# A change to a kernel

A Trainium2 kernel in raw Bass. Each change is traced through the code before it is run; then its result is given, and at the end why.

## The inputs

The reference program's inputs, by name, type and shape:

~~~text
L0_attn_x: float32 [4, 512, 256]
L0_attn_wq: float32 [256, 256]
L0_attn_wk: float32 [64, 256]
L0_attn_wv: float32 [64, 256]
L0_attn_wo: float32 [256, 256]
L0_ffn_SU_ug: float32 [256]
L0_ffn_SU_dp: float32 [1024]
L0_ffn_Wscale_ug: float32 [2048]
L0_ffn_Wscale_dp: float32 [256]
L0_ffn_W_up: float32 [1024, 256]
L0_ffn_W_gate: float32 [1024, 256]
L0_ffn_W_down: float32 [256, 1024]
L1_attn_weight_qkv: float32 [768, 256]
L1_attn_weight_out: float32 [256, 256]
L1_ffn_gate_weight: float32 [64, 256]
L1_ffn_e_score_correction_bias: float32 [64]
L1_ffn_gate_proj: float32 [64, 176, 256]
L1_ffn_up_proj: float32 [64, 176, 256]
L1_ffn_down_proj: float32 [64, 256, 176]
~~~

## The kernel

This version passes the check below. Parts that the changes do not touch are left out, as marked.

~~~python
import numpy as np
from contextlib import ExitStack
import concourse.bass as bass
from concourse import mybir
F32 = mybir.dt.float32
BF16 = mybir.dt.bfloat16
FP16 = mybir.dt.float16
U32 = mybir.dt.uint32
I32 = mybir.dt.int32
ALU = mybir.AluOpType
ACT = mybir.ActivationFunctionType
AX = mybir.AxisListType
P = 128
B, T, D = 4, 512, 256
TOK = B * T
NT = TOK // P
TPB = T // P
KD = D // P
# ... lines 19 to 33 left out
NE, TOPK, NG, TOPG = 64, 8, 8, 4
EPG = NE // NG
INTER1 = 176
HI1 = INTER1 // 2
RSCALE = 2.5
NBLK = (TOK * TOPK + NE * P) // P
BPN = 48
# ... lines 41 to 51 stand in the diff
def sbuf(ctx, nc, name, shape, dt=F32):
    return ctx.enter_context(nc.sbuf_tensor(name, shape, dt))
def psum(ctx, nc, name, shape, dt=F32):
    return ctx.enter_context(nc.psum_tensor(name, shape, dt))
def sems(ctx, nc, *names):
    return [ctx.enter_context(nc.semaphore(n)) for n in names]
def prime(eng, *semaphores):
    for s in semaphores:
        eng.sem_inc(s, 1)
def apart(eng, sem):
    eng.sem_inc(sem, 1)
class Chain:
    def __init__(self, eng, sem):
        self.eng, self.sem, self.base, self.n = eng, sem, 0, 0
    def did(self, ins):
        ins.then_inc(self.sem, 1)
        self.n += 1
    def last(self):
        self.eng.wait_ge(self.sem, self.base + self.n)
    def step(self, ins):
        self.did(ins)
        self.last()
    def enter(self, i, per):
        self.start = self.n
        self.base = i * per
    def leave(self, count, per):
        assert self.n - self.start == per, (self.n - self.start, per)
        self.base, self.n = 0, self.start + count * per
def layer0_dense(nc, t, x_sb, v_pad):
    ctx = ExitStack()
    with ctx:
        ident = sbuf(ctx, nc, "a_ident", [P, P])
# ... lines 84 to 111 left out
        sg = sbuf(ctx, nc, "a_sg", [P, 2, T])
        hT = sbuf(ctx, nc, "a_hT", [P, NI0, T])
        ps_gu = psum(ctx, nc, "a_ps_gu", [P, 4, 512])
# ... lines 115 to 117 left out
        (const_in, had_in, wgu_in, wd_in, wqkv_in, scale_in, dve_step, pool_step, had_ready, had_copied,
         down_had, down_copied, var_ready, std_ready, xn_ready, xT_ready, xT_copied,
         qkv_ready, qkv_copied, parts_ready, partsT_ready, partsT_copied, stored, gu_ready,
         silu_ready, h_ready, down_ready, added, w_ready, v_clear) = sems(
# ... lines 122 to 126 left out
        x_in = sems(ctx, nc, *(f"a_x_in{b}" for b in range(B)))
        block = ctx.enter_context(nc.Block())
        @block.sync
        def _(sp):
            prime(sp, stored)
            sp.dma_start(had[:, :, :], t["had"]).then_inc(had_in, 16)
            for m, name in enumerate(("w_gateT", "w_upT")):
                sp.dma_start(w_raw[:, :, m, :],
                             t[name].rearrange("(k p) i -> p k i", p=P)).then_inc(wgu_in, 16)
            sp.dma_start(wd_raw[:, :, :], t["w_downT"].rearrange("(j p) d -> p j d", p=P))\
              .then_inc(wd_in, 16)
            with sp.Fori(0, B) as n:
                sp.wait_ge(partsT_copied, 1 + (n + 1) * TPB)
                sp.dma_start(t["qk_parts"][bass.ds(n, 1)].rearrange("b m p s -> p (b m) s"),
                             stage[:, :, :]).then_inc(stored, 16)
            sp.wait_ge(stored, 1 + B * 16)
        @block.gpsimd
        def _(pool):
            pool.memset(v_pad[:, :, :, :], 0.0).then_inc(v_clear, 1)
            pool.wait_ge(v_clear, 1)
            pool.memset(v_pad[:, :, :, HD:HD + 1], 1.0).then_inc(v_clear, 1)
            ch = Chain(pool, pool_step)
            pool.wait_ge(down_copied, 1)
            src, dst = wd_a, wd_b
            for h in (1, 2, 4):
                a = src[:, :, :].rearrange("p (u r h) d -> p u r (h d)", r=2, h=h)
                o = dst[:, :, :].rearrange("p (u r h) d -> p u r (h d)", r=2, h=h)
                ch.did(nc.gpsimd.tensor_tensor(o[:, :, 0, :], a[:, :, 0, :], a[:, :, 1, :], ALU.add))
                ch.step(nc.gpsimd.tensor_tensor(o[:, :, 1, :], a[:, :, 0, :], a[:, :, 1, :], ALU.subtract))
                src, dst = dst, src
            pool.wait_ge(scale_in, 64)
            for j in range(NI0):
                ch.did(nc.gpsimd.tensor_scalar(dst[:, j, :], src[:, j, :], su_dp[:, j:j + 1], None,
                                               ALU.mult))
            ch.last()
            scale = ws_dp[:, :].rearrange("p (a d) -> p a d", a=1).to_broadcast([P, NI0, D])
            nc.gpsimd.tensor_tensor(w_down[:, :, :], dst[:, :, :], scale, ALU.mult).then_inc(w_ready, 1)
        @block.scalar
        def _(act):
# ... lines 166 to 173 left out
            for b in range(B):
                act.dma_start(x_sb[:, TPB * b:TPB * (b + 1), :],
                              t["x"][T * b:T * (b + 1), :].rearrange("(i p) d -> p i d", p=P))\
                   .then_inc(x_in[b], 16)
            act.dma_start(ident[:, :], t["ident"]).then_inc(const_in, 16)
# ... lines 179 to 184 left out
            for m in range(KD):
                for w in range(2):
                    for c in range(2):
                        s = (m * 2 + w) * 2 + c
                        act.wait_ge(had_ready, s + 1)
                        nc.scalar.activation(w_gu[:, m, w, c * 512:(c + 1) * 512], ps_gu[:, s % 4, :],
                                             ACT.Copy, scale=su_ug[:, m:m + 1]).then_inc(had_copied, 1)
# ... lines 192 to 194 left out
            nc.scalar.activation(wd_a[:, :, :].rearrange("p (c a) d -> p c (a d)", c=4),
                                 ps_gu[:, :, :], ACT.Copy).then_inc(down_copied, 1)
            act.wait_ge(v_clear, 2)
            with act.Fori(0, B) as n:
                act.wait_ge(gu_ready, 1 + n * NI0)
                for i in range(TPB):
                    act.wait_ge(xT_ready, 1 + n * TPB + i + 1)
                    nc.scalar.activation(xnT[:, :, i * P:(i + 1) * P],
                                         ps_x[:, i % 2, 0:D].rearrange("p (k c) -> p k c", k=KD),
                                         ACT.Copy).then_inc(xT_copied, 1)
                act.wait_ge(parts_ready, 1 + n * TPB * 2)
                for i in range(TPB):
                    act.wait_ge(qkv_ready, n * TPB + i + 1)
                    nc.scalar.activation(qk[:, i, :], ps_qkv[:, 0:QK], ACT.Copy).then_inc(qkv_copied, 1)
# ... lines 209 to 216 left out
                for i in range(NI0):
# ... lines 218 to 222 left out
                    nc.scalar.activation(sg[:, i % 2, :], ps_gu[:, 2 * (i % 2), :], ACT.Silu,
                                         scale=ws_ug[:, 1, i:i + 1]).then_inc(silu_ready, 1)
# ... lines 225 to 229 left out
        def _(dve):
# ... lines 231 to 244 left out
            PER = TPB * 10
            with dve.Fori(0, B) as n:
# ... lines 247 to 284 left out
                def gate(i):
                    dve.wait_ge(silu_ready, n * NI0 + i + 1)
                    if i == 0:
                        dve.wait_ge(down_ready, 1 + n * TPB)
                    nc.vector.scalar_tensor_tensor(hT[:, i, :], ps_gu[:, 2 * (i % 2) + 1, :],
                                                   ws_ug[:, 0, i:i + 1], sg[:, i % 2, :],
                                                   ALU.mult, ALU.mult).then_inc(h_ready, 1)
# ... lines 292 to 306 left out
        def _(pe):
# ... lines 308 to 381 left out
def layer0_attention(nc, t, v_pad, yn):
    ctx = ExitStack()
    with ctx:
        ident = sbuf(ctx, nc, "b_ident", [P, P])
# ... lines 386 to 401 left out
        ps_y = psum(ctx, nc, "b_ps_y", [P, 512])
# ... lines 403 to 410 left out
        block = ctx.enter_context(nc.Block())
# ... lines 412 to 416 left out
        def _(sp):
            sp.dma_start(mask[:, :], t["mask"]).then_inc(mask_in, 16)
            def load_k(b):
# ... lines 420 to 423 left out
                for i in range(NP_):
                    for j in range(NP_):
                        r = (i * NP_ + j) * HD
                        slot, row = ((6, 0), (7, 0), (7, 64))[j]
# ... lines 428 to 466 left out
        def _(act):
            prime(act, exp_done, y_copied)
            for b in range(B):
                with act.Fori(0, REP) as h:
                    hi = h + b * REP
                    def copy_y(G):
                        act.wait_ge(pv_done, 1 + hi * 2 + G + 1)
                        act.wait_ge(yT_ready, 1 + hi * 2)
                        nc.scalar.activation(y_raw[:, G, :], ps_y[:, :], ACT.Copy).then_inc(y_copied, 1)
                    act.wait_ge(pv_done, 1 + hi * 2)
                    for g in range(HKV):
                        gi = hi * HKV + g
                        for u in range(3):
                            act.wait_ge(st_ready, gi * 3 + u + 1)
                            n = UCOL[u + 1] - UCOL[u]
                            nc.scalar.activation(probs[:, g, UCOL[u]:UCOL[u + 1]], ps_e[:, u, 0:n],
                                                 ACT.Exp, scale=SCALE0).then_inc(exp_done, 1)
                        if g == 6:
                            copy_y(0)
                    copy_y(1)
        @block.vector
        def _(dve):
# ... lines 489 to 552 left out
        def _(pe):
            prime(pe, pv_done, yT_ready)
            for ph in range(B + 1):
# ... lines 556 to 630 left out
                if ph < B:
# ... lines 632 to 636 left out
                    nc.tensor.transpose(ps_t[:, 0, :], rowmax[:, :, :, :].rearrange("p g r a -> p (g r a)"),
                                        ident[:, :]).then_inc(mT_ready, 1)
def layer1_front(nc, t, x_sb, yn, qkv1, logits):
    ctx = ExitStack()
    with ctx:
        ident = sbuf(ctx, nc, "c_ident", [P, P])
# ... lines 643 to 648 left out
        xT = sbuf(ctx, nc, "c_xT", [P, 2, KD, P])
# ... lines 650 to 656 left out
        ps_xT = psum(ctx, nc, "c_ps_xT", [P, 512])
        ps_r = psum(ctx, nc, "c_ps_r", [P, 512])
        ps_qkv = psum(ctx, nc, "c_ps_qkv", [P, 2, 2, 512])
        (w_in, step, y_ready, yT_ready, yT_copied, o_ready, var_ready, std_ready, xn_ready,
         xn_stored, xT_ready, xT_copied, r_ready, r_copied, qkv_ready, qkv_copied, waits) = sems(
            ctx, nc, *("c_" + s for s in (
                "w_in step y_ready yT_ready yT_copied o_ready var_ready std_ready xn_ready "
                "xn_stored xT_ready xT_copied r_ready r_copied qkv_ready qkv_copied waits").split()))
        block = ctx.enter_context(nc.Block())
# ... lines 666 to 674 left out
        def _(sp):
            prime(sp, xn_stored)
            sp.dma_start(ident[:, :], t["ident"]).then_inc(w_in, 16)
            for w, name in ((w_o, "woT"), (w_r, "routerT"), (w_qkv, "w_qkv1T")):
                sp.dma_start(w[:, :, :], t[name].rearrange("(k p) i -> p k i", p=P)).then_inc(w_in, 16)
            def store(n, r, more):
                sp.wait_ge(xn_ready, n + 1)
                sp.dma_start(t["rows"][0:TOK].rearrange("(n p) d -> n p d", p=P)[bass.ds(n, 1), :, 0:D]
                             .rearrange("a p d -> p (a d)"), xn[:, r, :])\
                  .then_inc(xn_stored, 16)
            tiles(sp, store)
            sp.wait_ge(xn_stored, 1 + NT * 16)
        @block.gpsimd
        def _(pool):
            def copy(n, r, more):
                pool.wait_ge(yT_ready, 1 + (n + (r - 1) if r else n))
                nc.gpsimd.tensor_copy(y_cur[:, r, :], tile_of(yn, n)).then_inc(y_ready, 1)
            tiles(pool, copy)
        @block.scalar
        def _(act):
            prime(act, yT_copied, xT_copied, r_copied, qkv_copied)
            def copy_yT(n, r):
                act.wait_ge(yT_ready, 1 + n + 1)
                nc.scalar.activation(yT[:, r], ps_yT[:, 0:D].rearrange("p (k c) -> p k c", k=KD),
                                     ACT.Copy).then_inc(yT_copied, 1)
# ... lines 700 to 705 left out
            def tile(n, r, more):
                act.wait_ge(xT_ready, 1 + n + 1)
                nc.scalar.activation(xT[:, r], ps_xT[:, 0:D].rearrange("p (k c) -> p k c", k=KD),
                                     ACT.Copy).then_inc(xT_copied, 1)
# ... lines 710 to 714 left out
                nc.scalar.activation(tile_of(logits, n), ps_r[:, 0:NE], ACT.Copy).then_inc(r_copied, 1)
                act.wait_ge(qkv_ready, n + 1)
                nc.scalar.activation(tile_of(qkv1, n).rearrange("p (a c) -> p a c", a=2),
                                     ps_qkv[:, r, :, 0:384], ACT.Copy).then_inc(qkv_copied, 1)
            tiles(act, tile)
        @block.vector
        def _(dve):
            prime(dve, var_ready)
            ch = Chain(dve, step)
            def tile(n, r):
                dve.wait_ge(o_ready, n + 1)
                x = tile_of(x_sb, n)
                ch.step(nc.vector.tensor_tensor(x, x, ps_o[:, 0:D], ALU.add))
                apart(dve, waits)
                ch.step(nc.vector.bn_stats(stats[:, :], x))
                apart(dve, waits)
                ch.step(nc.vector.bn_aggr(mv[:, :], stats[:, :]))
                nc.vector.tensor_scalar(var[:, :], mv[:, 1:2], EPS, None, ALU.add).then_inc(var_ready, 1)
                dve.wait_ge(std_ready, n + 1)
                ch.step(nc.vector.reciprocal(rstd[:, :], std[:, :]))
                dve.wait_ge(xT_ready, 1 + (n - 1 if r else n))
                dve.wait_ge(xn_stored, 1 + ((n - 1 if r else n) * 16))
                nc.vector.tensor_scalar(xn[:, r, :], x, mv[:, 0:1], rstd[:, :],
                                        ALU.subtract, ALU.mult).then_inc(xn_ready, 1)
# ... lines 739 to 744 left out
        def _(pe):
            prime(pe, yT_ready, xT_ready)
            pe.wait_ge(w_in, 64)
            def transpose_y(n, r):
                pe.wait_ge(y_ready, n + 1)
                pe.wait_ge(yT_copied, 1 + n)
# ... lines 751 to 754 left out
            def output(n, r):
                pe.wait_ge(yT_copied, 1 + n + 1)
# ... lines 757 to 760 left out
                ins.then_inc(o_ready, 1)
# ... lines 762 to 764 left out
            def tile(n, r, more):
# ... lines 766 to 768 left out
                pe.wait_ge(xT_copied, 1 + n)
# ... lines 770 to 772 left out
                ins.then_inc(xT_ready, 1)
                if more == 2:
                    transpose_y(n + 2, r)
                pe.wait_ge(xT_copied, 1 + n + 1)
# ... lines 777 to 782 left out
                for c in range(2):
                    for k in range(KD):
                        ins = nc.tensor.matmul(ps_qkv[:, r, c, 0:384], xT[:, r, k, :],
                                               w_qkv[:, k, c * 384:(c + 1) * 384],
# ... lines 787 to 793 stand in the diff
        sums = sbuf(ctx, nc, "d_sums", [P, 2, P], BF16)
        order = sbuf(ctx, nc, "d_order", [P, 2, NG, NG])
        bias = sbuf(ctx, nc, "d_bias", [P, NE])
        tok_id = sbuf(ctx, nc, "d_tok_id", [P, NT])
# ... lines 798 to 808 stand in the diff
        tb = sbuf(ctx, nc, "d_tb", [P, NT * NE])
        hi = sbuf(ctx, nc, "d_hi", [P, NT * NG, 4])
# ... lines 811 to 822 left out
        pos = sbuf(ctx, nc, "d_pos", [P, 2, NT * 8])
# ... lines 824 to 826 left out
        oh_b = sbuf(ctx, nc, "d_oh_b", [P, NOH, NLOAD], FP16)
        ps_cum = psum(ctx, nc, "d_ps_cum", [P, 2, 512])
        ps_tot = psum(ctx, nc, "d_ps_tot", [P, 512])
        ps_inv = psum(ctx, nc, "d_ps_inv", [P, 512])
        (bias_in, const_in, step, sig_done, sel_ready, cum_ready, pos_ready, oh_ready, oh_ready_pool, oh_used, be_ready, be_out,
         be_in, w_ready, w_out, zeroed, cleared) = sems(
            ctx, nc, *("d_" + s for s in (
# ... lines 834 to 846 stand in the diff
            sp.dma_start(sums[:, :, :], t["sums"]).then_inc(const_in, 16)
            sp.dma_start(order[:, :, :, :].rearrange("p a g h -> p (a g h)"),
                         t["order"].partition_broadcast(P)).then_inc(const_in, 16)
            sp.dma_start(tok_id[:, :], t["tok_id"]).then_inc(const_in, 16)
            sp.dma_start(iota[:, :], t["iota"].partition_broadcast(P)).then_inc(const_in, 16)
# ... lines 852 to 861 stand in the diff
            sp.wait_ge(be_ready, 1)
            sp.dma_start(t["blocks"].rearrange("(c p) -> p c", p=P), be_i[:, :],
# ... lines 864 to 867 left out
            sp.dma_start(block_expert[:, :], t["blocks"].rearrange("(a c) -> a c", a=1))\
              .then_inc(be_in, 16)
# ... lines 870 to 876 stand in the diff
            pool.wait_ge(const_in, 6 * 16)
            pool.wait_ge(pos_ready, 1)
            for j in range(POOL - 1, NT * 8, POOL):
                one_hots(pool, nc.gpsimd, j, oh_ready_pool)
        @block.scalar
        def _(act):
            nc.scalar.activation(sc[:, :, :], logits[:, :, :], ACT.Sigmoid).then_inc(sig_done, 1)
        @block.vector
        def _(dve):
            ch = Chain(dve, step)
            V = nc.vector
            def tt(out, a, b, op):
                ch.step(V.tensor_tensor(out, a, b, op))
# ... lines 890 to 916 left out
            for x, y in ((ta, 0), (tb, 1)):
                x4 = x[:, :].rearrange("p (n g) -> p n g", g=NG * NG)
# ... lines 919 to 938 left out
            tt(w[:, :, :], sc[:, :, :], sel[:, :, :], ALU.mult)
            ch.step(V.tensor_reduce(wsum[:, :], w[:, :, :], AX.X, ALU.add))
            ch.step(V.tensor_scalar(wsum[:, :], wsum[:, :], 1e-20, None, ALU.add))
            ch.step(V.reciprocal(wsum[:, :], wsum[:, :]))
            ch.step(V.tensor_scalar(wsum[:, :], wsum[:, :], RSCALE, None, ALU.mult))
            V.tensor_tensor(w[:, :, :], w[:, :, :],
                            wsum[:, :].rearrange("p (n a) -> p n a", a=1).to_broadcast([P, NT, NE]),
                            ALU.mult).then_inc(w_ready, 1)
            dve.wait_ge(cum_ready, 1)
            ch.step(V.tensor_scalar(nb[:, 0, :], ps_tot[:, 0:NE], (P - 1) / 2, 1.0 / P, ALU.add, ALU.mult))
            ch.step(V.tensor_scalar(nb[:, 0, :], nb[:, 0, :], 2.0 ** 23, None, ALU.add))
            ch.step(V.tensor_scalar(nb[:, 0, :], nb[:, 0, :], -2.0 ** 23, 1.0, ALU.add, ALU.max))
            src = 0
            for k in range(6):
                a, b = nb[:, src, :], nb[:, 1 + k % 2, :]
                ch.did(V.tensor_copy(b[:, 0:1 << k], a[:, 0:1 << k]))
# ... lines 955 to 974 left out
            ch.did(V.tensor_scalar(pos_i[:, 0, :], slot_i[:, :], P - 1, None, ALU.bitwise_and))
            ch.step(V.tensor_scalar(pos_i[:, 1, :], slot_i[:, :], 7, None, ALU.logical_shift_right))
            V.tensor_copy(pos[:, :, :], pos_i[:, :, :]).then_inc(pos_ready, 1)
            dve.wait_ge(pos_ready, 1)
            for j in range(NT * 8):
# ... lines 980 to 989 stand in the diff
            pe.wait_ge(sel_ready, 1)
            half = NT // 2
            for a in range(2):
                nc.tensor.matmul(ps_cum[:, a, :], sums[:, 0, :],
                                 selb[:, a * half:(a + 1) * half, :].rearrange("p n e -> p (n e)"),
                                 start=True, stop=False, skip_group_check=True)
                last = (a + 1) * half - 1
# ... lines 997 to 1007 left out
            for j in range(NT * 8):
                if j % POOL == POOL - 1:
                    pe.wait_ge(oh_ready_pool, 2 * (j // POOL + 1))
                else:
# ... lines 1012 to 1021 stand in the diff
        w_o = sbuf(ctx, nc, "e_w_o", [P, KD, D])
# ... lines 1023 to 1034 stand in the diff
        e1 = sbuf(ctx, nc, "e_e1", [P, PAIRS, H1])
        mx = sbuf(ctx, nc, "e_mx", [P, H1])
        y1 = sbuf(ctx, nc, "e_y1", [P, D])
        yT = sbuf(ctx, nc, "e_yT", [P, KD, P])
        ps_xT = psum(ctx, nc, "e_ps_xT", [P, 512])
        ps_gu = psum(ctx, nc, "e_ps_gu", [P, 2, 512])
        ps_hT = psum(ctx, nc, "e_ps_hT", [P, 512])
        ps_y = psum(ctx, nc, "e_ps_y", [P, 512])
        ps_yT = psum(ctx, nc, "e_ps_yT", [P, 512])
# ... lines 1044 to 1072 stand in the diff
            sp.dma_start(iota[:, :], t["iota_f"].partition_broadcast(P)).then_inc(const_in, 16)
            sp.dma_start(w_o[:, :, :], t["wo1T"].rearrange("(k p) i -> p k i", p=P))\
              .then_inc(const_in, 16)
            def landed(e):
                sp.wait_ge(w_in[e % NW], (e // NW + 1) * 32)
                sp.sem_inc(w_ready, 1)
            for e in range(NE):
# ... lines 1080 to 1086 stand in the diff
                             t["e_down"][e].rearrange("p k d -> p (k d)")).then_inc(w_in[s], 16)
                if e:
                    landed(e - 1)
# ... lines 1090 to 1182 stand in the diff
                if k == 1:
                    ch.step(V.tensor_reduce(s.rearrange("p m h -> p (m h)"),
                                            prod[:, 0:m, :].rearrange("p m (h d) -> p (m h) d", d=DH1),
                                            AX.X, ALU.add))
# ... lines 1187 to 1200 left out
                if k == 7:
                    ch.step(V.tensor_tensor(
# ... lines 1203 to 1205 left out
                        .to_broadcast([P, m, H1, DH1]), ALU.mult))
                if k == 8:
                    V.tensor_reduce(y1[:, :], prod[:, 0:m, :].rearrange("p m d -> p d m"),
# ... lines 1209 to 1282 stand in the diff
                        ins = nc.tensor.transpose(ps_yT[:, a * P:(a + 1) * P],
                                                  y1[:, a * P:(a + 1) * P], ident[:, :])
                    ins.then_inc(yT_ready, 1)
                if k == 10:
                    pe.wait_ge(yT_copied, n * B + l + 1)
                    for a in range(KD):
# ... lines 1289 to 1328 stand in the diff
    with ctx:
        x_sb = sbuf(ctx, nc, "x_sb", [P, NT, D])
        yn = sbuf(ctx, nc, "yn", [P, NT, D])
        with nc.sbuf_tensor("v_pad", [P, NT, HKV, VW], F32) as v_pad:
            layer0_dense(nc, t, x_sb, v_pad)
# ... lines 1334 to 1346 stand in the diff
    h = np.array([[1.0]])
    while h.shape[0] < P:
        h = np.block([[h, h], [h, -h]])
    c["had"] = np.stack([h / 16, -h / 16, h / 32], axis=1).astype(np.float32)
    c["ident"] = np.eye(P, dtype=np.float32)
    causal = np.where(np.arange(P)[None, :] > np.arange(P)[:, None], -3e38, 0.0)
    c["mask"] = np.concatenate([np.zeros((P, T - P)), causal], axis=1).astype(np.float32)
    c["causal"] = causal.T.astype(np.dtype("bfloat16"))
    before = np.arange(P)[:, None] < np.arange(P)[None, :]
    c["sums"] = np.stack([before, np.ones((P, P))], axis=1).astype(np.dtype("bfloat16"))
# ... lines 1357 to 1364 stand in the diff
    pad = np.zeros((2, SROWS - MROW, T))
    pad[1, 0:NP_] = 1.0
    c["pad"] = pad.astype(np.dtype("bfloat16"))
    c["identb"] = np.eye(P).astype(np.dtype("bfloat16"))
    theta = (1.0 / 10000.0 ** (np.arange(0, HD, 2, dtype=np.float32) / HD)).astype(np.float32)
# ... lines 1370 to 1408 left out
~~~

## The check

Each version is built for the chip and then run in the instruction-level simulator with its race detector on. The run must end, and the outputs must be finite and agree with the reference within bounds. A version can fail by a data race, a semaphore race, a deadlock, NaN or inf, wrong values, a read of memory that it has not written, or a refusal by the build. The simulator fills memory that was never written with NaN and refuses most reads of bytes that still belong to an earlier tile.

## Change 1, to the kernel above

~~~diff
--- before.py
+++ after.py
@@ -41,11 +41,11 @@
 assert NBLK == TPB * BPN
 NLOAD = NBLK + 4
 ROW = D + NE
+PAD0 = 8
 SCRATCH = {
     "qk_parts": ((B, NP_ * 2 + 2, P, T), BF16),
-    "rows": ((TOK + P, ROW), F32),
-    "sums_a": ((TOK + P, D), F32),
-    "sums_b": ((TOK + P, D), F32),
+    "rows": ((TOK + PAD0 + P, ROW), F32),
+    "y8": (((TOK + PAD0 + P) * TOPK, D), F32),
     "blocks": ((2 * P,), I32),
     "blocks_f": ((2 * P,), F32),
 }
@@ -787,7 +787,7 @@
                                                start=(k == 0), stop=(k == KD - 1))
                 ins.then_inc(qkv_ready, 1)
             tiles(pe, tile)
-def layer1_routing(nc, t, logits, block_expert, expert_f, inv, last):
+def layer1_routing(nc, t, logits, block_expert, expert_f, inv, dst, last):
     ctx = ExitStack()
     with ctx:
         NOH, POOL = 10, 5
@@ -798,11 +798,15 @@
         iota = sbuf(ctx, nc, "d_iota", [P, NLOAD], FP16)
         blk_id = sbuf(ctx, nc, "d_blk_id", [P, 2])
         pad_id = sbuf(ctx, nc, "d_pad_id", [P, 1])
-        zeros = sbuf(ctx, nc, "d_zeros", [P, TOK * D // P])
+        zeros = sbuf(ctx, nc, "d_zeros", [P, ROW])
         val = sbuf(ctx, nc, "d_val", [P, NT, NE])
         v8 = sbuf(ctx, nc, "d_v8", [P, NT, 8])
         w = sbuf(ctx, nc, "d_w", [P, NT, NE])
         is_pad = sbuf(ctx, nc, "d_is_pad", [P, NLOAD])
+        code = sbuf(ctx, nc, "d_code", [P, NLOAD])
+        token = sbuf(ctx, nc, "d_token", [P, NLOAD], I32)
+        rank = sbuf(ctx, nc, "d_rank", [P, NLOAD], I32)
+        inv_f = sbuf(ctx, nc, "d_inv_f", [P, NLOAD])
         sc = sbuf(ctx, nc, "d_sc", [P, NT, NE])
         s4 = sbuf(ctx, nc, "d_s4", [P, NT, NE])
         ta = sbuf(ctx, nc, "d_ta", [P, NT * NE])
@@ -834,13 +838,16 @@
                 "bias_in const_in step sig_done sel_ready cum_ready pos_ready oh_ready oh_ready_pool oh_used be_ready be_out "
                 "be_in w_ready w_out zeroed cleared").split()))
         block = ctx.enter_context(nc.Block())
+        def slot_code(j):
+            i, k = j // 8, j % 8
+            return 2.0 ** (2 * k + i // (NT // 2) - 7)
         def one_hots(eng, E, j, ready):
             if j >= NOH:
                 eng.wait_ge(oh_used, j - NOH + 1)
             E.tensor_scalar(oh_p[:, j % NOH, :], iota[:, 0:P], pos[:, 0, j:j + 1],
                             tok_id[:, j // 8:j // 8 + 1], ALU.is_equal, ALU.mult).then_inc(ready, 1)
-            E.tensor_scalar(oh_b[:, j % NOH, :], iota[:, :], pos[:, 1, j:j + 1], None,
-                            ALU.is_equal).then_inc(ready, 1)
+            E.tensor_scalar(oh_b[:, j % NOH, :], iota[:, :], pos[:, 1, j:j + 1], slot_code(j),
+                            ALU.is_equal, ALU.mult).then_inc(ready, 1)
         @block.sync
         def _(sp):
             sp.dma_start(bias[:, :], t["router_bias"].partition_broadcast(P)).then_inc(bias_in, 16)
@@ -852,10 +859,8 @@
             sp.dma_start(blk_id[:, :], t["blk_id"]).then_inc(const_in, 16)
             sp.dma_start(pad_id[:, :], t["pad_id"]).then_inc(const_in, 16)
             sp.wait_ge(zeroed, 1)
-            for name in ("sums_a", "sums_b"):
-                sp.dma_start(t[name][0:TOK].rearrange("(p a) d -> p (a d)", p=P), zeros[:, :])\
-                  .then_inc(cleared, 16)
-            sp.dma_start(t["rows"][TOK:TOK + P, :], zeros[:, 0:ROW]).then_inc(cleared, 16)
+            sp.dma_start(t["rows"][TOK:TOK + P, :], zeros[:, :]).then_inc(cleared, 16)
+            sp.dma_start(t["rows"][TOK + P:TOK + P + PAD0, :], zeros[0:PAD0, :]).then_inc(cleared, 16)
             sp.wait_ge(w_ready, 1)
             sp.dma_start(t["rows"][0:TOK, D:ROW].rearrange("(n p) e -> p n e", p=P), w[:, :, :])\
               .then_inc(w_out, 16)
@@ -870,7 +875,7 @@
             sp.dma_start(expert_f[:, :], t["blocks_f"].partition_broadcast(P)).then_inc(be_in, 16)
             sp.wait_ge(be_in, 32)
             sp.wait_ge(w_out, 16)
-            sp.wait_ge(cleared, 48)
+            sp.wait_ge(cleared, 32)
         @block.gpsimd
         def _(pool):
             pool.memset(zeros[:, :], 0.0).then_inc(zeroed, 1)
@@ -980,10 +985,17 @@
                 if j % POOL != POOL - 1:
                     one_hots(dve, V, j, oh_ready)
             dve.wait_ge(oh_used, NT * 8)
-            ch.step(V.tensor_scalar(is_pad[:, :], ps_inv[:, 0:NLOAD], 0.0, pad_id[:, :],
-                                    ALU.is_equal, ALU.mult))
-            ch.step(V.scalar_tensor_tensor(inv[:, :], ps_inv[:, 0:NLOAD], -1.0, is_pad[:, :],
-                                           ALU.add, ALU.add))
+            ch.did(V.tensor_scalar(is_pad[:, :], ps_inv[:, 0:NLOAD], 0.0, pad_id[:, :],
+                                   ALU.is_equal, ALU.mult))
+            ch.step(V.tensor_copy(code[:, :], ps_inv[:, 0:NLOAD]))
+            bits = code[:, :].bitcast(I32)
+            ch.did(V.tensor_scalar(token[:, :], bits, 13, 2 * 1024 - 1,
+                                   ALU.logical_shift_right, ALU.bitwise_and))
+            ch.step(V.tensor_scalar(rank[:, :], bits, 24, None, ALU.logical_shift_right))
+            tt(inv_f[:, :], token[:, :], is_pad[:, :], ALU.add)
+            ch.did(V.tensor_copy(inv[:, :], inv_f[:, :]))
+            ch.step(V.tensor_scalar(inv_f[:, :], inv_f[:, :], float(TOPK), -60.0, ALU.mult, ALU.add))
+            ch.step(V.tensor_tensor(dst[:, :], inv_f[:, :], rank[:, :], ALU.add))
         @block.tensor
         def _(pe):
             pe.wait_ge(const_in, 6 * 16)
@@ -1012,10 +1024,10 @@
                     pe.wait_ge(oh_ready, 2 * (j - j // POOL + 1))
                 nc.tensor.matmul(ps_inv[:, 0:NLOAD], oh_p[:, j % NOH, :], oh_b[:, j % NOH, :],
                                  start=(j == 0), stop=(j == NT * 8 - 1)).then_inc(oh_used, 1)
-def layer1_experts(nc, t, x_sb, qkv1, block_expert, expert_f, inv, last):
+def layer1_experts(nc, t, x_sb, qkv1, block_expert, expert_f, inv, dst, last):
     ctx = ExitStack()
     with ctx:
-        NS, NW, NY = 4, 8, 4
+        NS, NW, NY, NQ = 6, 8, 4, 4
         PAIRS = B * (B + 1) // 2
         ident = sbuf(ctx, nc, "e_ident", [P, P])
         iota = sbuf(ctx, nc, "e_iota", [P, NE])
@@ -1023,12 +1035,12 @@
         w_gu = sbuf(ctx, nc, "e_w_gu", [P, NW, KD, 2 * INTER1])
         w_d = sbuf(ctx, nc, "e_w_d", [HI1, NW, 2, D])
         x = sbuf(ctx, nc, "e_x", [P, NS, ROW])
-        xT = sbuf(ctx, nc, "e_xT", [P, KD, P])
+        xT = sbuf(ctx, nc, "e_xT", [P, 2, KD * P])
         pick = sbuf(ctx, nc, "e_pick", [P, NE])
-        weight = sbuf(ctx, nc, "e_weight", [P, 2])
-        sg = sbuf(ctx, nc, "e_sg", [P, INTER1])
-        h = sbuf(ctx, nc, "e_h", [P, INTER1])
-        hT = sbuf(ctx, nc, "e_hT", [HI1, 2, P])
+        weight = sbuf(ctx, nc, "e_weight", [P, NQ])
+        sg = sbuf(ctx, nc, "e_sg", [P, 2, INTER1])
+        h = sbuf(ctx, nc, "e_h", [P, 2, INTER1])
+        hT = sbuf(ctx, nc, "e_hT", [HI1, 2, 2 * P])
         y = sbuf(ctx, nc, "e_y", [P, NY, D])
         prod = sbuf(ctx, nc, "e_prod", [P, B, D])
         s1 = sbuf(ctx, nc, "e_s1", [P, PAIRS, H1])
@@ -1044,29 +1056,23 @@
         ps_o = psum(ctx, nc, "e_ps_o", [P, 512])
         (const_in, w_ready, xT_ready, xT_copied, weighed, gu_ready, silu_ready, h_ready, hT_ready,
          hT_copied, y_ready, y_copied, waits, step, s_ready, e_ready, y1_ready, yT_ready,
-         yT_copied, o_ready, cleared) = sems(
+         yT_copied, o_ready) = sems(
             ctx, nc, *("e_" + s for s in (
                 "const_in w_ready xT_ready xT_copied weighed gu_ready silu_ready h_ready hT_ready "
                 "hT_copied y_ready y_copied waits step s_ready e_ready y1_ready yT_ready "
-                "yT_copied o_ready cleared").split()))
+                "yT_copied o_ready").split()))
         x_in = sems(ctx, nc, *(f"e_x_in{i}" for i in range(NS)))
         w_in = sems(ctx, nc, *(f"e_w_in{i}" for i in range(NW)))
-        added = sems(ctx, nc, "e_added0", "e_added1")
+        y_out = sems(ctx, nc, *(f"e_y_out{i}" for i in range(NY)))
         block = ctx.enter_context(nc.Block())
-        def part(c):
-            x = c - 1
+        def part(j):
+            n, x = divmod(j, BPN)
             if x < 4 * B:
-                return x // 4, x % 4
+                return n, x // 4, x % 4
             x -= 4 * B + 1
             if x < 0:
-                return B - 1, 5
-            return (x // 7, 6 + x % 7) if x < 7 * B else (0, None)
-        def steps(eng, body):
-            with eng.Fori(0, TPB) as n:
-                for c in range(1, BPN + 1):
-                    body(n, n * BPN + c, c)
-        def use(n, c, of):
-            return n * (BPN // of) + c // of
+                return n, B - 1, 5
+            return (n, x // 7, 6 + x % 7) if x < 7 * B else (n, 0, None)
         @block.sync
         def _(sp):
             sp.dma_start(ident[:, :], t["ident"]).then_inc(const_in, 16)
@@ -1080,7 +1086,7 @@
                 s = e % NW
                 if e >= NW:
                     blocks = sp.value_load(last[0:1, e - NW:e - NW + 1], min_val=1, max_val=NBLK)
-                    sp.wait_ge(y_ready, 1 + blocks)
+                    sp.wait_ge(y_ready, blocks)
                 sp.dma_start(w_gu[:, s].rearrange("p k i -> p (k i)"),
                              t["e_gu"][e].rearrange("p k i -> p (k i)")).then_inc(w_in[s], 16)
                 sp.dma_start(w_d[:, s].rearrange("p k d -> p (k d)"),
@@ -1090,93 +1096,85 @@
             landed(NE - 1)
         @block.gpsimd
         def _(pool):
-            pool.memset(y[:, 0, :], 0.0).then_inc(cleared, 1)
-            pool.wait_ge(cleared, 1)
-            for a in range(2):
-                for r in (0, P // 2):
-                    pool.dma_start(t[("sums_a", "sums_b")[a]][TOK + r:TOK + r + P // 2, :],
-                                   y[r:r + P // 2, 0, :]).then_inc(added[a], 16)
             def gather(j):
                 pool.indirect_dma_start(x[:, j % NS, :], None, t["rows"],
                                         bass.IndirectOffsetOnAxis(inv[:, j:j + 1], 0))\
                     .then_inc(x_in[j % NS], 16)
             for j in range(NS):
                 gather(j)
-            for j in range(1, NBLK + 1):
-                if j + NS - 1 < NLOAD - 2:
-                    pool.wait_ge(xT_ready, j)
-                    pool.wait_ge(weighed, j)
+            for j in range(NBLK):
+                pool.wait_ge(y_copied, j + 1)
+                pool.indirect_dma_start(t["y8"], bass.IndirectOffsetOnAxis(dst[:, j:j + 1], 0),
+                                        y[:, j % NY, :], None).then_inc(y_out[j % NY], 16)
+                if j + NS < NBLK:
+                    pool.wait_ge(xT_ready, j + 1)
+                    pool.wait_ge(weighed, j + 1)
                     apart(pool, waits)
-                    gather(j + NS - 1)
-                a = (j - 1) % 2
-                pool.wait_ge(y_copied, 1 + j)
-                pool.wait_ge(added[a], 32 + (j - 1) // 2 * 16)
-                apart(pool, waits)
-                pool.indirect_dma_start(t[("sums_a", "sums_b")[a]],
-                                        bass.IndirectOffsetOnAxis(inv[:, j - 1:j], 0),
-                                        y[:, (j - 1) % NY, :], None, compute_op=ALU.add)\
-                    .then_inc(added[a], 16)
-            for a in range(2):
-                pool.wait_ge(added[a], 32 + NBLK // 2 * 16)
-            for s in range(NS):
-                pool.wait_ge(x_in[s], (NLOAD - 2 - s + NS - 1) // NS * 16)
+                    gather(j + NS)
+            for b in range(NY):
+                pool.wait_ge(y_out[b], NBLK // NY * 16)
         @block.scalar
         def _(act):
-            prime(act, y_copied)
-            def silu(j, c):
+            def silu(j):
                 act.wait_ge(gu_ready, j + 1)
-                act.wait_ge(h_ready, j)
-                nc.scalar.activation(sg[:, :], ps_gu[:, c % 2, 0:INTER1], ACT.Silu)\
+                if j >= 2:
+                    act.wait_ge(h_ready, j - 1)
+                nc.scalar.activation(sg[:, j % 2, :], ps_gu[:, j % 2, 0:INTER1], ACT.Silu)\
                   .then_inc(silu_ready, 1)
-            silu(0, 0)
-            def step(n, j, c):
-                l, k = part(c)
+            def copy_y(j):
+                act.wait_ge(y_ready, j + 1)
+                act.wait_ge(weighed, j + 1)
+                if j >= NY:
+                    act.wait_ge(y_out[j % NY], j // NY * 16)
+                nc.scalar.activation(y[:, j % NY, :], ps_y[:, 0:D], ACT.Copy,
+                                     scale=weight[:, j % NQ:j % NQ + 1]).then_inc(y_copied, 1)
+            for j in range(NBLK + 2):
+                n, l, k = part(j) if j < NBLK else (0, 0, None)
+                if j < NBLK:
+                    silu(j)
                 if k == 10:
                     act.wait_ge(yT_ready, n * B + l + 1)
                     nc.scalar.activation(yT[:, :, :], ps_yT[:, 0:D].rearrange("p (k c) -> p k c", k=KD),
                                          ACT.Copy).then_inc(yT_copied, 1)
-                silu(j, c)
-                a = (c - 1) % 2
-                act.wait_ge(y_ready, 1 + j)
-                act.wait_ge(weighed, j)
-                act.wait_ge(added[a], 16 + use(n, c - 1, 2) * 16)
-                nc.scalar.activation(y[:, (c - 1) % NY, :], ps_y[:, 0:D], ACT.Copy, scale=weight[:, a:a + 1])\
-                  .then_inc(y_copied, 1)
                 if k == 5:
                     act.wait_ge(s_ready, n * B + B)
                     nc.scalar.activation(e1[:, :, :], s1[:, :, :], ACT.Exp,
                                          scale=SCALE1).then_inc(e_ready, 1)
-            steps(act, step)
+                if j >= 2:
+                    copy_y(j - 2)
         @block.vector
         def _(dve):
-            prime(dve, hT_copied)
             V = nc.vector
             ch = Chain(dve, step)
-            def copy_x(j, c):
+            def copy_x(j):
                 dve.wait_ge(xT_ready, j + 1)
-                V.tensor_copy(xT[:, :, :].rearrange("p k c -> p (k c)"), ps_xT[:, 0:D])\
-                 .then_inc(xT_copied, 1)
-            def weigh(j, c):
-                V.scalar_tensor_tensor(pick[:, :], iota[:, :], expert_f[:, bass.ds(j, 1)],
-                                       x[:, c % NS, D:ROW], ALU.is_equal, ALU.mult,
-                                       accum_out=weight[:, c % 2:c % 2 + 1]).then_inc(weighed, 1)
-            def gate(j, c):
+                V.tensor_copy(xT[:, j % 2, :], ps_xT[:, 0:D]).then_inc(xT_copied, 1)
+            def weigh(j):
+                if j >= NQ:
+                    dve.wait_ge(y_copied, j - NQ + 1)
+                if j:
+                    dve.wait_ge(weighed, j)
+                V.scalar_tensor_tensor(pick[:, :], iota[:, :], expert_f[:, j:j + 1],
+                                       x[:, j % NS, D:ROW], ALU.is_equal, ALU.mult,
+                                       accum_out=weight[:, j % NQ:j % NQ + 1]).then_inc(weighed, 1)
+            def gate(j):
                 dve.wait_ge(silu_ready, j + 1)
-                dve.wait_ge(hT_ready, j)
-                V.tensor_tensor(h[:, :], sg[:, :], ps_gu[:, c % 2, INTER1:2 * INTER1],
+                if j >= 2:
+                    dve.wait_ge(hT_ready, j - 1)
+                V.tensor_tensor(h[:, j % 2, :], sg[:, j % 2, :], ps_gu[:, j % 2, INTER1:2 * INTER1],
                                 ALU.mult).then_inc(h_ready, 1)
             def copy_h(j):
                 dve.wait_ge(hT_ready, j + 1)
-                dve.wait_ge(y_ready, 1 + j)
-                V.tensor_copy(hT[:, :, :].rearrange("p k c -> p (k c)"), ps_hT[0:HI1, 0:2 * P])\
-                 .then_inc(hT_copied, 1)
+                if j >= 2:
+                    dve.wait_ge(y_ready, j - 1)
+                V.tensor_copy(hT[:, j % 2, :], ps_hT[0:HI1, 0:2 * P]).then_inc(hT_copied, 1)
             def attention(n, l, k):
                 i = n * B + l
                 m = l + 1
                 s, e = (x[:, l * m // 2:l * m // 2 + m, :] for x in (s1, e1))
                 def cols(a, b, c):
                     x4 = qkv1[:, :, c * D:(c + 1) * D].rearrange("p (l n) d -> p l n d", n=TPB)
-                    return x4[:, a:b, bass.ds(n, 1), :].rearrange("p l n d -> p l (n d)")
+                    return x4[:, a:b, n, :]
                 if k == 0:
                     ch.step(V.tensor_tensor(prod[:, 0:m, :], cols(l, l + 1, 0).to_broadcast([P, m, D]),
                                             cols(0, m, 1), ALU.mult))
@@ -1209,74 +1207,76 @@
                                     AX.X, ALU.add).then_inc(y1_ready, 1)
                 if k == 11:
                     dve.wait_ge(o_ready, i + 1)
-                    o = x_sb[:, :, :].rearrange("p (l n) d -> p l n d", n=TPB)
-                    o = o[:, l, bass.ds(n, 1), :].rearrange("p n d -> p (n d)")
+                    o = x_sb[:, :, :].rearrange("p (l n) d -> p l n d", n=TPB)[:, l, n, :]
                     ch.step(V.tensor_tensor(o, o, ps_o[:, 0:D], ALU.add))
-            copy_x(0, 0)
-            weigh(0, 0)
-            gate(0, 0)
-            copy_x(1, 1)
-            PER = B * 8
-            with dve.Fori(0, TPB) as n:
-                ch.enter(n, PER)
-                for c in range(1, BPN + 1):
-                    j = n * BPN + c
+            copy_x(0)
+            weigh(0)
+            for j in range(NBLK + 1):
+                if j + 1 < NBLK:
+                    copy_x(j + 1)
+                if j >= 1:
                     copy_h(j - 1)
-                    gate(j, c)
-                    copy_x(j + 1, c + 1)
-                    dve.wait_ge(weighed, j)
-                    dve.wait_ge(y_copied, 1 + j - 1)
-                    weigh(j, c)
-                    attention(n, *part(c))
-                ch.leave(TPB, PER)
+                if j < NBLK:
+                    gate(j)
+                if j + 1 < NBLK:
+                    weigh(j + 1)
+                if j < NBLK:
+                    attention(*part(j))
         @block.tensor
         def _(pe):
-            prime(pe, y_ready)
             pe.wait_ge(const_in, 48)
-            def transpose_x(n, j, c):
-                pe.wait_ge(x_in[c % NS], (use(n, c, NS) + 1) * 16)
-                pe.wait_ge(xT_copied, j)
+            def transpose_x(j):
+                pe.wait_ge(x_in[j % NS], (j // NS + 1) * 16)
+                if j:
+                    pe.wait_ge(xT_copied, j)
                 for k in range(KD):
                     ins = nc.tensor.transpose(ps_xT[:, k * P:(k + 1) * P],
-                                              x[:, c % NS, k * P:(k + 1) * P], ident[:, :])
+                                              x[:, j % NS, k * P:(k + 1) * P], ident[:, :])
                 ins.then_inc(xT_ready, 1)
             def expert_of(j):
-                return pe.value_load(block_expert[0:1, bass.ds(j, 1)], min_val=0, max_val=NE - 1)
-            def gate_up(j, c, expert):
+                return pe.value_load(block_expert[0:1, j:j + 1], min_val=0, max_val=NE - 1)
+            def gate_up(j, expert):
                 pe.wait_ge(xT_copied, j + 1)
                 pe.wait_ge(w_ready, expert + 1)
                 for k in range(KD):
                     ins = nc.tensor.matmul(
-                        ps_gu[:, c % 2, 0:2 * INTER1], xT[:, k, :],
+                        ps_gu[:, j % 2, 0:2 * INTER1], xT[:, j % 2, k * P:(k + 1) * P],
                         w_gu[:, bass.ds(expert & (NW - 1), 1), k, :].rearrange("p a i -> p (a i)"),
                         start=(k == 0), stop=(k == KD - 1))
                 ins.then_inc(gu_ready, 1)
             def transpose_h(j):
                 pe.wait_ge(h_ready, j + 1)
-                pe.wait_ge(hT_copied, 1 + j)
+                if j:
+                    pe.wait_ge(hT_copied, j)
                 for k in range(2):
                     ins = nc.tensor.transpose(ps_hT[0:HI1, k * P:(k + 1) * P],
-                                              h[:, k * HI1:(k + 1) * HI1], ident[:, :])
+                                              h[:, j % 2, k * HI1:(k + 1) * HI1], ident[:, :])
                 ins.then_inc(hT_ready, 1)
             def down(j, expert):
-                pe.wait_ge(hT_copied, 1 + j + 1)
-                pe.wait_ge(y_copied, 1 + j)
+                pe.wait_ge(hT_copied, j + 1)
+                if j:
+                    pe.wait_ge(y_copied, j)
                 for k in range(2):
                     ins = nc.tensor.matmul(
-                        ps_y[:, 0:D], hT[:, k, :],
+                        ps_y[:, 0:D], hT[:, j % 2, k * P:(k + 1) * P],
                         w_d[:, bass.ds(expert & (NW - 1), 1), k, :].rearrange("p a d -> p (a d)"),
                         start=(k == 0), stop=(k == 1))
                 ins.then_inc(y_ready, 1)
-            transpose_x(0, 0, 0)
-            gate_up(0, 0, expert_of(0))
-            transpose_x(0, 1, 1)
-            def step(n, j, c, before):
-                expert = expert_of(j)
-                transpose_h(j - 1)
-                gate_up(j, c, expert)
-                transpose_x(n, j + 1, c + 1)
-                down(j - 1, before)
-                l, k = part(c)
+            transpose_x(0)
+            now, before, oldest = expert_of(0), None, None
+            for j in range(NBLK + 2):
+                after = None
+                if j < NBLK:
+                    gate_up(j, now)
+                if j + 1 < NBLK:
+                    after = expert_of(j + 1)
+                    transpose_x(j + 1)
+                if 1 <= j <= NBLK:
+                    transpose_h(j - 1)
+                if j >= 2:
+                    down(j - 2, oldest)
+                now, before, oldest = after, now, before
+                n, l, k = part(j) if j < NBLK else (0, 0, None)
                 if k == 9:
                     pe.wait_ge(y1_ready, n * B + l + 1)
                     for a in range(KD):
@@ -1289,40 +1289,38 @@
                         ins = nc.tensor.matmul(ps_o[:, 0:D], yT[:, a, :], w_o[:, a, :],
                                                start=(a == 0), stop=(a == KD - 1))
                     ins.then_inc(o_ready, 1)
-                return expert
-            with pe.Fori(0, TPB) as n:
-                expert = expert_of(n * BPN)
-                for c in range(1, BPN + 1):
-                    expert = step(n, n * BPN + c, c, expert)
 def layer1_combine(nc, t, x_sb):
     ctx = ExitStack()
     with ctx:
-        sums = [sbuf(ctx, nc, f"f_sums_{s}", [P, NT, D]) for s in "ab"]
+        NB = 8
+        y8 = sbuf(ctx, nc, "f_y8", [P, NB, TOPK, D])
+        total = sbuf(ctx, nc, "f_total", [P, NT, D])
         step, ready, stored = sems(ctx, nc, "f_step", "f_ready", "f_stored")
-        sums_in = sems(ctx, nc, *(f"f_sums_in{b}" for b in range(B)))
+        y_in = sems(ctx, nc, *(f"f_y_in{b}" for b in range(NB)))
         block = ctx.enter_context(nc.Block())
-        def part(x, b):
-            return x[b * T:(b + 1) * T, :].rearrange("(i p) d -> p i d", p=P)
         @block.sync
         def _(sp):
-            for b in range(B):
-                for x, name in zip(sums, ("sums_a", "sums_b")):
-                    sp.dma_start(x[:, b * TPB:(b + 1) * TPB, :], part(t[name], b))\
-                      .then_inc(sums_in[b], 16)
-            for b in range(B):
-                sp.wait_ge(ready, b + 1)
-                sp.dma_start(part(t["out"], b), sums[0][:, b * TPB:(b + 1) * TPB, :])\
-                  .then_inc(stored, 16)
-            sp.wait_ge(stored, B * 16)
+            for i in range(NT):
+                b = i % NB
+                if i >= NB:
+                    sp.wait_ge(step, i - NB + 1)
+                sp.dma_start(y8[:, b].rearrange("p k d -> p (k d)"),
+                             t["y8"][i * P * TOPK:(i + 1) * P * TOPK].rearrange("(p k) d -> p (k d)", k=TOPK))\
+                  .then_inc(y_in[b], 16)
+        @block.scalar
+        def _(act):
+            for i in range(NT):
+                act.wait_ge(ready, i + 1)
+                act.dma_start(t["out"][i * P:(i + 1) * P, :], total[:, i, :]).then_inc(stored, 16)
+            act.wait_ge(stored, NT * 16)
         @block.vector
         def _(dve):
-            for b in range(B):
-                a = slice(b * TPB, (b + 1) * TPB)
-                dve.wait_ge(sums_in[b], 32)
-                nc.vector.tensor_tensor(sums[0][:, a, :], sums[0][:, a, :], sums[1][:, a, :], ALU.add)\
-                  .then_inc(step, 1)
-                dve.wait_ge(step, b + 1)
-                nc.vector.tensor_tensor(sums[0][:, a, :], sums[0][:, a, :], x_sb[:, a, :], ALU.add)\
+            for i in range(NT):
+                dve.wait_ge(y_in[i % NB], (i // NB + 1) * 16)
+                nc.vector.tensor_reduce(total[:, i, :], y8[:, i % NB].rearrange("p k d -> p d k"),
+                                        AX.X, ALU.add).then_inc(step, 1)
+                dve.wait_ge(step, i + 1)
+                nc.vector.tensor_tensor(total[:, i, :], total[:, i, :], x_sb[:, i, :], ALU.add)\
                   .then_inc(ready, 1)
 def kernel_program(nc, t):
     ctx = ExitStack()
@@ -1334,13 +1332,14 @@
             layer0_attention(nc, t, v_pad, yn)
         qkv1 = sbuf(ctx, nc, "qkv1", [P, NT, 3 * D])
         inv = sbuf(ctx, nc, "inv", [P, NLOAD], U32)
+        dst = sbuf(ctx, nc, "dst", [P, NLOAD], U32)
         block_expert = sbuf(ctx, nc, "block_expert", [1, 2 * P], I32)
         expert_f = sbuf(ctx, nc, "expert_f", [P, 2 * P])
         last = sbuf(ctx, nc, "last", [1, NE], I32)
         with nc.sbuf_tensor("logits", [P, NT, NE], F32) as logits:
             layer1_front(nc, t, x_sb, yn, qkv1, logits)
-            layer1_routing(nc, t, logits, block_expert, expert_f, inv, last)
-        layer1_experts(nc, t, x_sb, qkv1, block_expert, expert_f, inv, last)
+            layer1_routing(nc, t, logits, block_expert, expert_f, inv, dst, last)
+        layer1_experts(nc, t, x_sb, qkv1, block_expert, expert_f, inv, dst, last)
         layer1_combine(nc, t, x_sb)
 def constants():
     c = {}
@@ -1357,8 +1356,9 @@
     g = np.arange(NG)
     c["order"] = np.stack([g[None, :] < g[:, None], g[None, :] > g[:, None]])\
         .astype(np.float32).reshape(-1)
-    c["tok_id"] = (1 + np.arange(P)[:, None] + P * np.arange(NT)[None, :]).astype(np.float32)
-    c["pad_id"] = (1 + TOK + np.arange(P)[:, None]).astype(np.float32)
+    c["tok_id"] = (1 + (np.arange(P)[:, None] + P * (np.arange(NT)[None, :] % (NT // 2))) / 1024.0)\
+        .astype(np.float32)
+    c["pad_id"] = (TOK + PAD0 + np.arange(P)[:, None]).astype(np.float32)
     c["iota_f"] = np.arange(NE).astype(np.float32)
     c["blk_id"] = (np.arange(P)[:, None] + P * np.arange(2)[None, :]).astype(np.float32)
     c["iota"] = np.arange(NLOAD).astype(np.float16)
~~~

### Trace

**Step 1. Hunks in order.**
- Constants: `PAD0 = 8`; `rows` has TOK+136 rows; `y8` has (TOK+136)·8 rows of 256 floats and replaces `sums_a/b`.
- Routing: a `dst` argument, a smaller `zeros`, and new `code`, `token`, `rank`, `inv_f`. `oh_b` is scaled by `slot_code(j)`; `cleared` has two DMAs and a wait of 32.
- Routing tail: `inv` and `dst` are decoded from float bits in `ps_inv`.
- Experts: NS 6, NQ 4; `xT`, `sg`, `h`, `hT` get two slots; semaphores `y_out[4]` replace `added`. The loops are unrolled, and a plain scatter into `y8` replaces the accumulate.
- Combine: eight `y8` slots, a reduce over k, then add `x_sb`; ACT stores.
- Program and constants: `dst`, `tok_id`, `pad_id`.

**Step 2. Does the code survive FP16 and decode?** `tok_id` = 1+t/1024 with t = p+128(i%8), 10 mantissa bits. `slot_code` = 2^(2k+hi-7), from 2^-7 to 2^8, exact in FP16. The dtype of `oh_p` is left out, but it formerly carried integers up to 2048. One term per slot is nonzero, so the fp32 sum is exact. The exponent field is 120+2k+hi. Shift 13 and mask 2047 gives hi·1024+t, the token. Shift 24 gives 60+k. `dst` = 8·token-60+60+k = 8·token+k. For token 0, k 0 that is 0; for 2047, k 7 it is 16383. This closes.

**Step 3. Pads.** `ps_inv` is 0, so token and rank are 0 and `is_pad` = 2056+p. `inv` is 2056..2183; `rows` has 2184 rows. Rows 2048..2175 and 2176..2183 are zeroed by the two DMAs, each adding 16, matching `wait_ge(cleared, 32)`. Pad `dst` = 8(2056+p)-60 = 16388+8p, at most 17404 < 17472. No pad meets a token row. Within one DMA the indices are unique. Across blocks, the same p gives the same row (step 8).

**Step 4. Decode ordering.** `is_pad` and `code` both read `ps_inv` after `wait_ge(oh_used, NT * 8)`. `token` and `rank` follow a `step`. `tensor_copy(inv, inv_f)` is only `did`, then `inv_f` is rewritten in place: is this WAR safe? The stale-read warning of the Trainium skill (VectorE) concerns read-after-write, whereas here the earlier op is the reader; whether the detector wants a wait for this pair is not shown. The later `step` waits for both. Shift and mask are both bit operations on I32 input and output. Likely closed.

**Step 5. PE/DVE/ACT pipeline.** Iteration j: PE does gate_up(j), transpose_x(j+1), transpose_h(j-1), down(j-2). DVE does copy_x(j+1), copy_h(j-1), gate(j), weigh(j+1). ACT does silu(j), copy_y(j-2).
- j=0: DVE's `copy_x(0)` needs xT_ready 1, issued before PE's loop. gate_up(0) needs xT_copied 1. silu(0) and gate(0) follow.
- j=2: down(0) needs hT_copied 1 from DVE iteration 1; copy_y(0) needs y_ready 1 and weighed 1.
- j=100: gate_up(100) reuses `ps_gu` slot 0. Its wait xT_copied ≥ 101 comes from copy_x(100) in DVE iteration 99, behind gate(98), which waited silu_ready 99. Both old readers are done. copy_x(100) writes xT slot 0 after xT_ready 101, which is behind gate_up(98) on PE.
- `sg` has h_ready j-1, `h` has hT_ready j-1, `hT` has y_ready j-1, and `ps_y` has y_copied j.
- j=192, 193: transpose_h(191), down(190), then down(191) and copy_y(190), copy_y(191). DVE's last trip supplies copy_h(191).

No cycle appears. `ps_hT` and `ps_xT` are guarded by hT_copied j and xT_copied j.

**Step 6. Attention phases.** x=16 is k=5, then 7 phases for each of 4 l, ending at x=44. copy_yT at k=10 needs the PE transpose from the iteration before; DVE's k=11 needs the previous iteration's o_ready. `n` is now an integer, and `x4[:, a:b, n, :]` has shape [P, b-a, D]. Some attention lines are left out. Chain base stays 0 with monotone counts, so `ch.step` works.

**Step 7. Gathers, y slots, weights.** Gather j+6 overwrites x slot j%6 after xT_ready j+1 and weighed j+1, its two readers. Pool also waits y_copied j+1, needing progress only to iteration j+2; rows through j+5 are present, so no deadlock. `copy_y(4)` waits y_out[0] ≥ 16, and final waits are 48·16 = 768. Each `y_out` has one DMA in flight. weigh(j) waits y_copied j-3 before reusing weight slot j%4. The removed prime on `y_ready` matches `wait_ge(y_ready, blocks)`.

**Step 8. What orders two scatters into `y8`?** The removed line is `pool.wait_ge(added[a], 32 + (j - 1) // 2 * 16)`, which serialized writes to each sums array. The new Pool code waits only `y_copied, j + 1`, then issues. Scatter j+1 needs copy_y(j+1), whose y_out wait covers scatter j-3. Thus scatters j, j+1, j+2 and j+3 have no `y_out` wait among them. Real tokens give disjoint rows. Pads do not: partition p always writes row 16388+8p. There are 16384 assignments; with 64 experts near 256 each, about 2.5 blocks per expert uses about 160 of 192 blocks. Trailing blocks are wholly padding, so for example scatters 188 and 189 write the same 128 DRAM rows. Even at the extreme, rounding up 64 counts leaves at least one idle block, next to a usually part-padded one. The Trainium skill (DMA) states that two DMAs through the same engine or queue are not ordered and only the completion semaphore orders them. Values are equal (zero weight), so data are harmless, but the accesses overlap with nothing between them. Whether the detector resolves indirect DRAM destinations is not shown.

**Step 9. Combine and space.** Every row 0..16383 of `y8` is written once by a real token, and Pool waits for all scatters. Slot reuse: `wait_ge(step, i - NB + 1)`, the reduce that read it. `total` is added after step i+1, and ACT stores after ready i+1. SBUF: y8 64 KiB, total 16, x_sb 16, yn 16, qkv1 48, plus small, about 164 KiB, well inside. Reduction is fp32.

**Step 10. Weighing.** Decode, pipeline and counts hold. The one open place is the write-after-write on pad rows of `y8` among up to four unordered scatters. It is present on every schedule with all-pad trailing blocks. The forecast is a data race in DRAM; the chief doubt is whether indirect writes are tracked.

Verdict before the run: it fails with a data race (chance of passing: 45 in 100).

### Result

The version failed with a data race.

~~~text
RaceCondition: Single-core race (core 0)
WRITE(y8) without proper synchronization with prior op WRITE(y8) that updates e_y_out2 to 96, but this WRITE only waited on e_y_out2 >= 80. Both are SDMA packets (numbered per (queue, engine) ring, over the whole run, in the order their producers registered them): prior is packet #50 on SWDGE queue 0 (qPoolDynamic) engine 8; current is packet #52 on SWDGE queue 0 (qPoolDynamic) engine 8: same ring (engine 8), but no packet from #50 up to (not including) #52 carries DMB or WB, and a bit on the later packet itself orders nothing before it. Remedy: DMB or WB on the earlier packet (or one between  [cut]
Prior Instruction I-7766 :  PL DMACopy out=[dt.float32@y8_set:[[256, 17472], [1, 256]]] in=[dt.float32@e_y_set+512:[[1024, 128], [1, 256]], dt.uint32@dst_set+22:[[196, 128], [1, 1]], R[Pool_last_index_7764]] queue=qPoolDynamic mode=Copy oob_is_err=True cce_op=AluOpType.bypass single_packet=False ant_dge_precooked=False  update:S[e_y_out2]+=16
Current Instruction I-7776 :  PL DMACopy out=[dt.float32@y8_set:[[256, 17472], [1, 256]]] in=[dt.float32@e_y_set+768:[[1024, 128], [1, 256]], dt.uint32@dst_set+23:[[196, 128], [1, 1]], R[Pool_last_index_7774]] queue=qPoolDynamic mode=Copy oob_is_err=True cce_op=AluOpType.bypass single_packet=False ant_dge_precooked=False  update:S[e_y_out3]+=16
~~~

## Trying a fix

Step 8 found it. The prior write is scatter 22 (`dst_set+22`), which brings `e_y_out2` to 96; scatter 23 (`dst_set+23`) inherits only 80, from scatter 18. Likely shared pad rows overlap; the remedy text is cut. Each scatter needs its predecessor's completion.

~~~diff
--- before.py
+++ after.py
@@ -1105,4 +1105,6 @@
             for j in range(NBLK):
                 pool.wait_ge(y_copied, j + 1)
+                if j:
+                    pool.wait_ge(y_out[(j - 1) % NY], ((j - 1) // NY + 1) * 16)
                 pool.indirect_dma_start(t["y8"], bass.IndirectOffsetOnAxis(dst[:, j:j + 1], 0),
                                         y[:, j % NY, :], None).then_inc(y_out[j % NY], 16)
~~~

Before scatter 23, Pool now waits for `e_y_out2` at 96, and the chain covers every earlier scatter. The next increment of each awaited semaphore is issued after its wait, so counts stay exact. No new cycle arises, because an issued scatter needs no later engine work, and no space is added. The remaining risk is a second fault beyond block 23 or in the combine, which this failure hid; passing is the likelier outcome. Chance of passing: 77 in 100.

The patched version passed the check.

The run confirms that ordering the scatters cures the fault for the check; it was not run on a chip. The patch adds more order than needed: it gives up the overlap of scatters, real rows included, and Pool's later gathers wait too. "Each scatter needs its predecessor's completion" says too much: only scatters that share a pad row need an order, and distinct pad addresses would also do. That pad rows overlap was marked likely. The message prints no row numbers, but real rows are distinct, so if the checker compares rows, a row that both scatters write must be a pad row.

## Why change 1 failed

The deciding rule is the Trainium skill's (DMA), and the message agrees: one queue or engine does not order two writes; a completion wait does.

The old kernel waited on `added[a]` before each scatter into an array, so two scatters into one array were never open together.

A chip's output would not suffer: pad rows of `rows` are zero, so both writes carry zeros, and combine reads only `y8` rows 0 to 16383. This follows from the code; not run.

On a chip. Only the checker objects to this; by the code and the pages no harm to the result on a chip follows (not run).

The trace in hindsight. The forecast was right. Step 8 decided it, by computing 16388+8p and finding up to four scatters without a completion wait between them.

One overstatement in step 8: "waits only `y_copied, j + 1`". Between scatters Pool also waits `xT_ready` and `weighed` for the gather while j+6 < 192; neither covers any of the scatters still open, so the finding stands.

Its example, blocks 188 and 189, rests on block placement in left-out lines; the checker stopped earlier, at 22 and 23. The doubt in steps 8 and 10, whether indirect destinations are tracked, is settled: they are. That the first report was not at scatters 0 and 1, equally unordered, suggests tracking by row. Step 2's reliance on the unprinted dtype of `oh_p` is not tested by this failure, but the patched version keeps the same coding and passes.

To carry over. When serialized accumulating scatters become plain scatters with several in flight, compute the destination index of the padding slots across blocks as well as the real ones: any row two in-flight scatters share needs a completion wait or a distinct address.
